# A change to a kernel

A Trainium2 kernel in raw Bass. Each change is traced through the code before it is run; then its result is given, and at the end why.

## The kernel

This version passes the check below. Parts that the changes do not touch are left out, as marked.

~~~python
import numpy as np
import concourse.bass as bass
from concourse import mybir
from contextlib import ExitStack
def gnn_ffn_kernel(nc, x, src, dst, edge_weight, gnn_w, gnn_b, wg, bg, w1, b1, w2, b2, out):
    f32 = mybir.dt.float32
    i32 = mybir.dt.int32
    ALU = mybir.AluOpType
    ACT = mybir.ActivationFunctionType
    AX = mybir.AxisListType
    ds = bass.ds
    P = 128
    N, D = x.shape
    E = src.shape[0]
    NX, H = w1.shape[0], w1.shape[2]
    HOPS = gnn_w.shape[0] // D - 1
    TOPK = 2
    KD = D // P
    KH = H // P
    NT = -(-N // P)
    TAIL = N - (NT - 1) * P
    G = 7
    NG = NT // G
    assert NG * G == NT and KD == 2 and HOPS == 3
    ET = -(-E // P)
    U = 8
    IT = -(-(ET + NT - 1) // U)
    CH = -(-IT * U // P)
    NP = CH * P
    EFULL = E // P
    EREST = E - EFULL * P
    assert EREST > 0 and IT % 2 == 0
    FT = -(-(TOPK * N + NX * (P - 1)) // P)
    FT += FT % 2
    FROWS = FT * P
    DUMMY = TOPK * P
    EPS = 1e-5
    FAR = float(NT * P - 1)
    edges_d = nc.dram_tensor("edge_rows", (NP, 3 * P), i32, kind="Internal").ap()
    pairwin_d = nc.dram_tensor("pair_window", (NP,), i32, kind="Internal").ap()
    table_d = [nc.dram_tensor(f"hop_table_{h}", (NT * P, D), f32, kind="Internal").ap() for h in range(HOPS)]
    xe_d = nc.dram_tensor("expert_rows", (FROWS + P * TOPK, D), f32, kind="Internal").ap()
    ye_d = nc.dram_tensor("expert_out", (FROWS + P * TOPK, D), f32, kind="Internal").ap()
    ctx = ExitStack()
    with ctx:
        def sb(name, shape, dt=f32):
            return ctx.enter_context(nc.sbuf_tensor(name, shape, dt))
        def sem(name):
            return ctx.enter_context(nc.semaphore(name))
        acc0 = sb("acc0", [P, NT, D])
        acc1 = sb("acc1", [P, NT * D])
        acc2 = sb("acc2", [P, NT * D])
        accs = [acc1[:, :].rearrange("p (n d) -> p n d", d=D), acc2[:, :].rearrange("p (n d) -> p n d", d=D), acc0]
# ... lines 54 to 58 left out
        b2_sb = acc2[:, KH * NX * D:KH * NX * D + NX * D]
        tables = sb("tables", [P, 3 * NP])
        src_t = tables[:, 0:NP].bitcast(i32)
        rel_t = tables[:, NP:2 * NP]
        wgt_t = tables[:, 2 * NP:3 * NP]
        work = sb("work", [P, 7680])
        wlin = work[:, 0:KD * 4 * D].rearrange("p (k m) -> p k m", k=KD)
        xn = work[:, 2048:2048 + G * D].rearrange("p (g d) -> p g d", g=G)
        xnT = work[:, 3840:3840 + G * D].rearrange("p (g k t) -> p g k t", g=G, k=KD)
        t3 = work[:, 5632:5632 + G * D].rearrange("p (g d) -> p g d", g=G)
        rows = work[:, 0:U * D].rearrange("p (u d) -> p u d", u=U)
        place = work[:, 2048:2048 + U * P].rearrange("p (u n) -> p u n", u=U)
        pairwin = work[0:1, 5632:5632 + NP].bitcast(i32)
        RT = NT * NX
        score = tables[:, 0:RT].rearrange("p (n e) -> p n e", e=NX)
        eq = tables[:, RT:2 * RT].rearrange("p (n e) -> p n e", e=NX)
        hot1 = tables[:, 2 * RT:3 * RT].rearrange("p (n e) -> p n e", e=NX)
        hot2 = tables[:, 3 * RT:4 * RT].rearrange("p (n e) -> p n e", e=NX)
        mask = tables[:, 4 * RT:5 * RT]
        mask3 = mask.rearrange("p (n e) -> p n e", e=NX)
        rank = tables[:, 5 * RT:6 * RT].rearrange("p (n e) -> p n e", e=NX)
        total = tables[:, 6 * RT:7 * RT].rearrange("p (e n) -> p e n", e=NX)
        incl = tables[:, 7 * RT:8 * RT].rearrange("p (e n) -> p e n", e=NX)
        excl = tables[:, 8 * RT:9 * RT].rearrange("p (e n) -> p e n", e=NX)
        xs = work[:, 0:2 * D].rearrange("p (j d) -> p j d", j=2)
        xsT = work[:, 512:512 + 2 * D].rearrange("p (j k t) -> p j k t", j=2, k=KD)
        hid = work[:, 1024:1024 + 2 * H].rearrange("p (j m) -> p j m", j=2)
        act_ = work[:, 2048:2048 + 2 * H].rearrange("p (j m) -> p j m", j=2)
        actT = work[:, 3072:3072 + 2 * H].rearrange("p (j k t) -> p j k t", j=2, k=KH)
        ys = work[:, 4096:4096 + 2 * D].rearrange("p (j d) -> p j d", j=2)
        y1 = work[:, 0:G * D].rearrange("p (g d) -> p g d", g=G)
        y2 = work[:, 2048:2048 + G * D].rearrange("p (g d) -> p g d", g=G)
        ident = sb("ident", [P, P])
# ... lines 92 to 97 left out
        col_f = sb("col_f", [P, P])
# ... lines 99 to 106 left out
        bias_b = sb("bias_b", [P, D])
        wg_sb = sb("wg_sb", [P, KD, NX])
        bg_b = sb("bg_b", [P, NX])
# ... lines 110 to 119 left out
        idx_g = sb("idx_g", [P, 2, U], i32)
# ... lines 121 to 123 left out
        moments = sb("moments", [P, NT, 2])
        std = sb("std", [P, G])
        rstd = sb("rstd", [P, NT])
# ... lines 127 to 135 left out
        ps = ctx.enter_context(nc.psum_tensor("ps", [P, 8, 512], f32))
# ... lines 137 to 147 left out
        s_winout = sem("pair_windows_stored")
        s_winin = sem("pair_windows_loaded")
# ... lines 150 to 161 left out
        s_xn = sem("xn_ready")
        s_xnps = sem("xn_transposed")
        s_xnT = sem("xnT_ready")
        s_lin = sem("products_ready")
        s_takenA = sem("products_taken_by_scalar")
        s_takenV = sem("products_taken_by_vector")
        s_t3 = sem("table_rows_staged")
        s_t3free = sem("table_rows_free")
        s_t3out = sem("table_rows_written")
        s_t1 = sem("second_sums_started")
        s_bias = sem("bias_added")
        s_idx = sem("gather_indices_ready")
        s_rows = [sem(f"rows_gathered_{j}") for j in range(U)]
        s_place = sem("placement_ready")
        s_pair = sem("pair_products")
        s_acc = sem("pair_accumulated")
        s_tabout = sem("hop_table_written")
# ... lines 179 to 204 left out
        PAIRS = IT * U
        def load_registers(eng, name, count, source):
            regs = [eng.alloc_register(f"{name}_{k}") for k in range(count)]
            eng.load(regs, source)
            return regs
        block = ctx.enter_context(nc.Block())
        @block.sync
        def _(sp):
            full = (NT - 1) * P
            sp.dma_start(acc0[:, 0:NT - 1, :], x[0:full, :].rearrange("(n p) d -> p n d", p=P)).then_inc(s_x, 16)
            sp.wait_ge(s_xpad, 1)
            sp.dma_start(acc0[0:TAIL, NT - 1, :], x[full:N, :]).then_inc(s_x, 16)
            for k in range(HOPS + 1):
                sp.dma_start(wlin[:, :, (HOPS - k) * D:(HOPS - k + 1) * D],
                             gnn_w[k * D:(k + 1) * D, :].rearrange("(h p) c -> p h c", p=P)).then_inc(s_wlin, 16)
            sp.dma_start(bias_b[:, :], gnn_b.rearrange("(a n) -> a n", a=1).broadcast_to([P, D])).then_inc(s_small, 16)
            sp.dma_start(bg_b[:, :], bg.rearrange("(a n) -> a n", a=1).broadcast_to([P, NX])).then_inc(s_small, 16)
            sp.dma_start(wg_sb[:, :, :], wg.rearrange("(h p) c -> p h c", p=P)).then_inc(s_small, 16)
            sp.wait_ge(s_tile, 1)
            with nc.allow_non_contiguous_dma(reason="one value of each pair"):
                sp.dma_start(pairwin_d.rearrange("(c p) -> p c", p=P), win_i[:, :]).then_inc(s_winout, 16)
            sp.wait_ge(s_cst, 1)
            ZC = 14
            zrows = xe_d.shape[0]
            zt = zrows // P
            for a in range(0, zt, ZC):
                b = min(zt, a + ZC)
                sp.dma_start(xe_d[a * P:b * P, :].rearrange("(n p) d -> p n d", p=P),
                             zeros[:, :].unsqueeze(1).broadcast_to([P, b - a, D])).then_inc(s_zero, 16)
            sp.dma_start(ye_d[FROWS:FROWS + DUMMY, :].rearrange("(n p) d -> p n d", p=P),
                         zeros[:, :].unsqueeze(1).broadcast_to([P, TOPK, D])).then_inc(s_yzero, 16)
            with sp.Fori(0, NG) as i:
                sp.wait_ge(s_t3, i * G + G)
                sp.dma_start(table_d[0].rearrange("(n p) d -> p n d", p=P)[:, ds(i * G, G), :], t3).then_inc(s_t3out, 16)
                sp.wait_ge(s_t3out, i * 16 + 16)
                sp.sem_inc(s_t3free, 1)
            sp.wait_ge(s_winout, 16)
            sp.dma_start(pairwin, pairwin_d.rearrange("(a n) -> a n", a=1)).then_inc(s_winin, 16)
            for h in range(HOPS - 1):
                sp.wait_ge(s_acc, U + (h + 1) * PAIRS)
                sp.dma_start(table_d[h + 1].rearrange("(n p) d -> p n d", p=P), accs[h]).then_inc(s_tabout, 16)
                sp.wait_ge(s_tabout, 16 * (h + 1))
                if h == 0:
                    for k in range(KD):
                        sp.dma_start(w1_sb[:, k, :].rearrange("p (e m) -> p e m", e=NX),
                                     w1[:, k * P:(k + 1) * P, :].rearrange("e p m -> p e m")).then_inc(s_w, 16)
# ... lines 251 to 256 left out
            sp.wait_ge(s_disp, 16 * TOPK * NT)
            sp.dma_start(xs[:, 0, :], xe_d[0:P, :]).then_inc(s_xs[0], 16)
            with sp.Fori(0, FT // 2) as i:
                for j in range(2):
                    sp.wait_ge(s_xsps, i * 2 + (2 + j))
                    sp.dma_start(xs[:, (1 + j) % 2, :], xe_d[ds((i * 2 + (1 + j)) * P, P), :]).then_inc(s_xs[(1 + j) % 2], 16)
            with sp.Fori(0, NG - 1) as i:
                sp.wait_ge(s_add2, i * G + 2 * G)
                sp.dma_start(out[0:(NG - 1) * G * P, :].rearrange("(n p) d -> p n d", p=P)[:, ds(i * G, G), :],
                             acc0[:, ds(i * G, G), :]).then_inc(s_out, 16)
            sp.wait_ge(s_add2, NT + G)
            sp.dma_start(out[(NG - 1) * G * P:(NT - 1) * P, :].rearrange("(n p) d -> p n d", p=P),
                         acc0[:, (NG - 1) * G:NT - 1, :]).then_inc(s_out, 16)
            sp.dma_start(out[(NT - 1) * P:N, :], acc0[0:TAIL, NT - 1, :]).then_inc(s_out, 16)
            sp.wait_ge(s_out, 16 * (NG + 1))
        @block.gpsimd
        def _(pool):
            def hold(semaphore, value):
                pool.wait_ge(semaphore, value)
                pool.sem_inc(s_held, 1)
# ... lines 277 to 281 left out
            pool.memset(ones[:, :], 1.0).then_inc(s_cst, 1)
            pool.memset(ident[:, :], 0.0).then_inc(s_cst, 1)
            pool.memset(eps_t[:, :], EPS).then_inc(s_cst, 1)
            pool.wait_ge(s_cst, 8)
# ... lines 286 to 294 left out
            for h in range(HOPS):
                if h == 0:
                    pool.wait_ge(s_table, 3 * CH)
                    pool.wait_ge(s_t3out, 16 * NG)
                else:
                    pool.wait_ge(s_tabout, 16 * h)
                with pool.Fori(0, IT // 2) as i:
                    for b in range(2):
                        for j in range(U):
                            if j % 2 == 0:
                                hold(s_pair, i * (2 * U) + (h * PAIRS + b * U + j + 2))
                            if j == 0:
                                pool.tensor_copy(idx_g[:, b, :], src_t[:, ds(i * (2 * U) + b * U, U)]).then_inc(s_idx, 1)
                                hold(s_idx, i * 2 + (h * IT + b + 1))
                            pool.indirect_dma_start(out=rows[:, j, :], out_offset=None, in_=table_d[h][:, :],
                                                    in_offset=bass.IndirectOffsetOnAxis(ap=idx_g[:, b, j:j + 1], axis=0)).then_inc(s_rows[j], 16)
            pool.wait_ge(s_zero, 16 * ZERO_DMAS)
            with pool.Fori(0, NG) as i:
                hold(s_didx, i + 1)
                for j in range(G):
                    hold(s_xn, i * G + (2 * NT + j + 1))
                    for k in range(TOPK):
                        pool.indirect_dma_start(out=xe_d[:, :],
                                                out_offset=bass.IndirectOffsetOnAxis(ap=idx_s[:, k, j:j + 1], axis=0),
                                                in_=xn[:, j, :], in_offset=None).then_inc(s_disp, 16)
                pool.wait_ge(s_disp, i * (16 * TOPK * G) + 16 * TOPK * G)
                pool.sem_inc(s_dispfree, 1)
# ... lines 322 to 345 left out
        def _(act):
# ... lines 347 to 357 left out
                act.dma_start(last_i[:, :], edges_d[:, 2 * P - 1:2 * P].rearrange("(c p) a -> p (c a)", p=P)).then_inc(s_last, 16)
            for c in range(CH):
                act.wait_ge(s_tabps, 3 * c + 3)
                for k, t in enumerate((src_t, rel_t, wgt_t)):
                    act.activation(t[:, c * P:(c + 1) * P], ps[:, c % 2, k * P:(k + 1) * P], ACT.Copy).then_inc(s_table, 1)
            act.sem_inc(s_xnT, G)
            act.sem_inc(s_takenA, 1)
            act.sem_inc(s_t3free, 1)
            def xnT_copies(i, first_tile, after):
                act.wait_ge(s_mom, i + (first_tile // G + 1))
                act.activation(std[:, :], moments[:, ds(i * G, G), 1], ACT.Sqrt, bias=eps_t[:, :]).then_inc(s_std, 1)
                for j in range(G + 1):
                    if j >= 2 and after is not None:
                        after(i, j - 2)
                    if j == G:
                        break
                    act.wait_ge(s_xnps, i * G + (first_tile + G + j + 1))
                    act.wait_ge(s_lin, i * G + (first_tile + j + 1))
                    act.activation(xnT[:, j, :, :], ps[:, j % 4, 0:D].rearrange("p (k t) -> p k t", k=KD),
                                   ACT.Copy).then_inc(s_xnT, 1)
                if after is not None:
                    after(i, G - 1)
            def take(i, j):
                act.wait_ge(s_lin, i * G + (G + j + 1))
                if j == 0:
                    act.wait_ge(s_t3free, i + 1)
                act.activation(t3[:, j, :], ps[:, 4 + 2 * (j % 2), 0:D], ACT.Copy).then_inc(s_t3, 1)
                act.activation(accs[0][:, ds(i * G + j, 1), :].squeeze(1), ps[:, 4 + 2 * (j % 2), D:2 * D], ACT.Copy).then_inc(s_takenA, 1)
            with act.Fori(0, NG) as i:
                xnT_copies(i, 0, take)
            with act.Fori(0, NG) as i:
                xnT_copies(i, NT, None)
            act.sem_inc(s_xsT, 2)
            act.sem_inc(s_act, 2)
            act.sem_inc(s_actT, 2)
            def copy_xT(s, j):
                act.wait_ge(s_xsps, s + 3)
                act.wait_ge(s_h, s + 1)
                act.activation(xsT[:, j, :, :], ps[:, j, 0:D].rearrange("p (k t) -> p k t", k=KD), ACT.Copy).then_inc(s_xsT, 1)
            def gelu(s, j):
                act.wait_ge(s_hb, s + 3)
                act.wait_ge(s_actps, s + 1)
                act.activation(act_[:, j, :], hid[:, j, :], ACT.Gelu).then_inc(s_act, 1)
            def copy_actT(s, j):
                act.wait_ge(s_actps, s + 3)
                act.wait_ge(s_y, s + 1)
                act.activation(actT[:, j, :, :], ps[:, 4 + j, :].rearrange("p (k t) -> p k t", k=KH), ACT.Copy).then_inc(s_actT, 1)
            copy_xT(0, 0)
            copy_xT(1, 1)
# ... lines 407 to 419 left out
        def _(dve):
            chained = [0]
            def chain(ins):
                chained[0] += 1
                ins.then_inc(s_v, 1)
                dve.wait_ge(s_v, chained[0])
            dve.memset(acc0[:, NT - 1, :], 0.0).then_inc(s_xpad, 1)
            dve.wait_ge(s_cst, 10)
            dve.tensor_copy(col_f[:, :], col_i[:, :]).then_inc(s_vc, 1)
            dve.tensor_copy(pair_f[:, :], pair_i[:, :]).then_inc(s_vc, 1)
            dve.wait_ge(s_vc, 2)
            dve.tensor_scalar(win_f[:, :], col_f[:, 0:NT], 1.0, None, ALU.add).then_inc(s_vc, 1)
            dve.tensor_scalar(edge_f[:, :], col_f[:, 0:NT], float(P), float(P), ALU.mult, ALU.add).then_inc(s_vc, 1)
            dve.tensor_scalar(rev_f[:, :], col_f[:, 0:NX], -1.0, float(NX), ALU.mult, ALU.add).then_inc(s_vc, 1)
            dve.tensor_scalar(valid[:, :], pair_f[:, 0:1], float(TAIL), None, ALU.is_lt).then_inc(s_vc, 1)
            dve.wait_ge(s_vc, 6)
            for k in range(TOPK):
# ... lines 437 to 439 left out
            for c in range(CH):
                dve.tensor_scalar(passed[:, c, :], edge_f[:, 0:NT - 1], last_f[:, c:c + 1], None, ALU.is_gt).then_inc(s_passed, 1)
            dve.wait_ge(s_first, 1)
            chain(dve.tensor_tensor(first[:, :], ps[:, 0, 0:NT - 1], win_f[:, 0:NT - 1], ALU.add))
# ... lines 444 to 449 left out
            dve.tensor_copy(tile_i[:, :], tile_f[:, :]).then_inc(s_tile, 1)
            dve.wait_ge(s_stage, 16 * CH)
            for c in range(CH):
                dve.tensor_copy(stagef[:, c, 0:P], stage[:, c, 0:P]).then_inc(s_stagef, 1)
                dve.tensor_scalar(stagef[:, c, P:2 * P], stage[:, c, P:2 * P], win128[:, c:c + 1], None,
                                  ALU.subtract).then_inc(s_stagef, 1)
            dve.sem_inc(s_takenV, 1)
            def norm(i, first_tile):
                for j in range(G):
                    dve.bn_stats(stats[:, j, :], acc0[:, ds(i * G + j, 1), :].squeeze(1)).then_inc(s_stats, 1)
                dve.wait_ge(s_stats, i * G + (first_tile + G))
                dve.sem_inc(s_statsheld, 1)
                for j in range(G):
                    dve.bn_aggr(moments_g[:, j, :], stats[:, j, :]).then_inc(s_momg, 1)
                dve.wait_ge(s_momg, i * G + (first_tile + G))
                dve.tensor_copy(moments[:, ds(i * G, G), :], moments_g[:, :, :]).then_inc(s_mom, 1)
                dve.wait_ge(s_mom, i + (first_tile // G + 1))
                dve.wait_ge(s_std, i + (first_tile // G + 1))
                dve.reciprocal(rstd[:, ds(i * G, G)], std[:, :]).then_inc(s_rstd, 1)
                dve.wait_ge(s_rstd, i + (first_tile // G + 1))
            def centre(i, j):
                dve.tensor_scalar(xn[:, j, :], acc0[:, ds(i * G + j, 1), :].squeeze(1), moments[:, ds(i * G + j, 1), 0],
                                  rstd[:, ds(i * G + j, 1)], ALU.subtract, ALU.mult).then_inc(s_xn, 1)
            dve.wait_ge(s_x, 32)
            dve.wait_ge(s_small, 48)
            dve.wait_ge(s_table, 3 * CH)
            with dve.Fori(0, NG) as i:
                norm(i, 0)
                for j in range(G):
                    dve.wait_ge(s_xnps, i * G + (j + 1))
                    centre(i, j)
                dve.wait_ge(s_xn, i * G + G)
                for j in range(G):
                    node = acc0[:, ds(i * G + j, 1), :].squeeze(1)
                    dve.tensor_tensor(node, node, bias_b[:, :], ALU.add).then_inc(s_bias, 1)
                for j in range(G):
                    node = acc0[:, ds(i * G + j, 1), :].squeeze(1)
                    dve.wait_ge(s_lin, i * G + (G + j + 1))
                    dve.wait_ge(s_bias, i * G + (j + 1))
                    dve.tensor_copy(accs[1][:, ds(i * G + j, 1), :].squeeze(1), ps[:, 5 + 2 * (j % 2), 0:D]).then_inc(s_t1, 1)
                    dve.tensor_tensor(node, node, ps[:, 5 + 2 * (j % 2), D:2 * D], ALU.add).then_inc(s_takenV, 1)
            dve.wait_ge(s_winin, 16)
            dve.wait_ge(s_takenA, 1 + NT)
            dve.wait_ge(s_takenV, 1 + NT)
            dve.wait_ge(s_t1, NT)
            dve.sem_inc(s_acc, U)
            for h in range(HOPS):
                with dve.Fori(0, IT) as i:
                    regs = load_registers(dve, f"window_{h}", U, pairwin[0:1, ds(i * U, U)])
                    wins = [dve.snap(r, min_val=0, max_val=NT - 1) for r in regs]
                    for j in range(U):
                        dve.wait_ge(s_pair, i * U + (h * PAIRS + j + 1))
                        dve.tensor_scalar(place[:, j, :], col_f[:, :], rel_t[:, ds(i * U + j, 1)], wgt_t[:, ds(i * U + j, 1)],
                                          ALU.is_equal, ALU.mult).then_inc(s_place, 1)
                    for j in range(U):
                        dve.wait_ge(s_pair, i * U + (h * PAIRS + U + j + 1))
                        dve.wait_ge(s_acc, i * U + (h * PAIRS + U + j))
                        window = accs[h][:, ds(wins[j], 1), :].squeeze(1)
                        dve.tensor_tensor(window, window, ps[:, j, 0:D], ALU.add).then_inc(s_acc, 1)
            dve.wait_ge(s_acc, U + HOPS * PAIRS)
            with dve.Fori(0, NG) as i:
                norm(i, NT)
                for j in range(G):
                    dve.wait_ge(s_xnps, i * G + (NT + j + 1))
                    centre(i, j)
                for j in range(G):
                    dve.wait_ge(s_lin, i * G + (NT + G + j + 1))
                    dve.tensor_tensor(score[:, ds(i * G + j, 1), :].squeeze(1), ps[:, 4 + 2 * (j % 2), 0:NX], bg_b[:, :],
                                      ALU.add).then_inc(s_takenV, 1)
            dve.wait_ge(s_takenV, 1 + 2 * NT)
            rev3 = rev_f[:, :].unsqueeze(1).broadcast_to([P, NT, NX])
            def wide(a):
                return a.unsqueeze(2).broadcast_to([P, NT, NX])
            for k, hot in enumerate((hot1, hot2)):
                chain(dve.tensor_reduce(best[:, 2 * k, :], score, AX.X, ALU.max))
                chain(dve.tensor_tensor(eq, score, wide(best[:, 2 * k, :]), ALU.is_equal))
# ... lines 526 to 530 left out
            chain(dve.tensor_tensor(mask3, hot1, hot2, ALU.add))
            dve.tensor_scalar(mask3[:, NT - 1, :], mask3[:, NT - 1, :], valid[:, 0:1], None, ALU.mult).then_inc(s_mask, 1)
            dve.wait_ge(s_rank, 2)
            chain(dve.tensor_copy(rank, ps[:, 0, 0:RT].rearrange("p (n e) -> p n e", e=NX)))
# ... lines 535 to 568 left out
            def bias_hidden(s, j, e):
                dve.wait_ge(s_h, s + 3)
                dve.wait_ge(s_act, s + 1)
                dve.tensor_tensor(hid[:, j, :], ps[:, 2 + j, :], b1_sb[:, ds(e * H, H)], ALU.add).then_inc(s_hb, 1)
            def bias_out(s, j, e):
                dve.wait_ge(s_y, s + 3)
                dve.wait_ge(s_ysfree, s + 1)
                dve.tensor_tensor(ys[:, j, :], ps[:, 6 + j, 0:D], b2_sb[:, ds(e * D, D)], ALU.add).then_inc(s_yb, 1)
            def experts(s, count, name):
                regs = load_registers(dve, name, count, owner_i[0:1, ds(s, count)])
                return [dve.snap(r, min_val=0, max_val=NX - 1) for r in regs]
# ... lines 580 to 592 left out
            with dve.Fori(0, NG) as i:
# ... lines 594 to 597 left out
                for j in range(G):
                    node = acc0[:, ds(i * G + j, 1), :].squeeze(1)
                    dve.wait_ge(s_add1, i * G + (j + 1))
                    dve.tensor_tensor(node, node, y2[:, j, :], ALU.add).then_inc(s_add2, 1)
        @block.tensor
        def _(pe):
            pe.wait_ge(s_cst, 10)
            for c in range(CH):
                pe.wait_ge(s_passed, c + 1)
                last = pe.matmul(ps[:, 0, 0:NT - 1], ones[:, :], passed[:, c, :], start=(c == 0), stop=(c == CH - 1))
            last.then_inc(s_first, 1)
            pe.wait_ge(s_tile, 1)
            for c in range(CH):
# ... lines 611 to 613 left out
                for k in range(3):
                    a = stage[:, c, 2 * P:3 * P].bitcast(f32) if k == 2 else stagef[:, c, k * P:(k + 1) * P]
                    pe.transpose(ps[:, c % 2, k * P:(k + 1) * P], a, ident[:, :]).then_inc(s_tabps, 1)
            pe.wait_ge(s_table, 3 * CH)
            pe.sem_inc(s_xnps, G)
            pe.sem_inc(s_lin, G)
            def turn_nodes(i, first_tile, j):
                if j < G:
                    pe.wait_ge(s_xn, i * G + (first_tile + j + 1))
                    pe.wait_ge(s_xnT, i * G + (first_tile + G - 2 + j))
                    for k in range(KD):
                        last = pe.transpose(ps[:, j % 4, k * P:(k + 1) * P],
                                            xn[:, j, k * P:(k + 1) * P], ident[:, :])
                    last.then_inc(s_xnps, 1)
            pe.wait_ge(s_wlin, 16 * (HOPS + 1))
            with pe.Fori(0, NG) as i:
                turn_nodes(i, 0, 0)
                for j in range(G):
                    turn_nodes(i, 0, j + 1)
                    pe.wait_ge(s_xnT, i * G + (G + j + 1))
                    pe.wait_ge(s_takenA, i * G + max(j, 1))
                    pe.wait_ge(s_takenV, i * G + max(j, 1))
                    for b in range(2):
                        for k in range(KD):
                            last = pe.matmul(ps[:, 4 + 2 * (j % 2) + b, :], xnT[:, j, k, :], wlin[:, k, b * 2 * D:(b + 1) * 2 * D],
                                             start=(k == 0), stop=(k == KD - 1))
                    last.then_inc(s_lin, 1)
            pe.wait_ge(s_takenA, 1 + NT)
            pe.wait_ge(s_takenV, 1 + NT)
            pe.sem_inc(s_pair, U)
            for h in range(HOPS):
                with pe.Fori(0, IT) as i:
                    for j in range(U):
                        pe.wait_ge(s_rows[j], i * 16 + (h * IT * 16 + 16))
                        pe.wait_ge(s_place, i * U + (h * PAIRS + j + 1))
                        pe.wait_ge(s_acc, i * U + (h * PAIRS + j + 1))
                        pe.matmul(ps[:, j, 0:D], place[:, j, :], rows[:, j, :], start=True, stop=True).then_inc(s_pair, 1)
            with pe.Fori(0, NG) as i:
                turn_nodes(i, NT, 0)
                for j in range(G):
                    turn_nodes(i, NT, j + 1)
                    pe.wait_ge(s_xnT, i * G + (NT + G + j + 1))
                    pe.wait_ge(s_takenV, i * G + (NT + max(j, 1)))
                    for k in range(KD):
                        last = pe.matmul(ps[:, 4 + 2 * (j % 2), 0:NX], xnT[:, j, k, :], wg_sb[:, k, :],
                                         start=(k == 0), stop=(k == KD - 1))
                    last.then_inc(s_lin, 1)
            pe.wait_ge(s_mask, 1)
            pe.matmul(ps[:, 0, 0:RT], below[:, :], mask, start=True, stop=True).then_inc(s_rank, 1)
            pe.matmul(ps[:, 1, 0:RT], ones[:, :], mask, start=True, stop=True).then_inc(s_rank, 1)
            pe.wait_ge(s_route, 1)
            pe.wait_ge(s_w, 16 * (KD + KH + 2))
            for s_ in (s_xsps, s_h, s_actps, s_y):
                pe.sem_inc(s_, 2)
            def turn_x(s, j, loads):
                pe.wait_ge(s_xs[j], loads)
                pe.wait_ge(s_xsT, s + 1)
                for k in range(KD):
                    last = pe.transpose(ps[:, j, k * P:(k + 1) * P], xs[:, j, k * P:(k + 1) * P], ident[:, :])
                last.then_inc(s_xsps, 1)
            def hidden(s, j, e):
                pe.wait_ge(s_xsT, s + 3)
                pe.wait_ge(s_hb, s + 1)
                for k in range(KD):
                    last = pe.matmul(ps[:, 2 + j, :], xsT[:, j, k, :], w1_sb[:, k, ds(e * H, H)], start=(k == 0), stop=(k == KD - 1))
                last.then_inc(s_h, 1)
            def turn_act(s, j):
                pe.wait_ge(s_act, s + 3)
                pe.wait_ge(s_actT, s + 1)
                for k in range(KH):
                    last = pe.transpose(ps[:, 4 + j, k * P:(k + 1) * P], act_[:, j, k * P:(k + 1) * P], ident[:, :])
                last.then_inc(s_actps, 1)
            def down(s, j, e):
                pe.wait_ge(s_actT, s + 3)
                pe.wait_ge(s_yb, s + 1)
                for k in range(KH):
                    last = pe.matmul(ps[:, 6 + j, 0:D], actT[:, j, k, :], w2_sb[:, k, ds(e * D, D)], start=(k == 0), stop=(k == KH - 1))
                last.then_inc(s_y, 1)
            def experts(s, count, name):
                regs = load_registers(pe, name, count, owner_i[0:1, ds(s, count)])
                return [pe.snap(r, min_val=0, max_val=NX - 1) for r in regs]
# ... lines 695 to 713 left out
EDGE_DMAS = 12
ZERO_DMAS = 8
_INS = ['x', 'src', 'dst', 'edge_weight', 'L0_gnn_shared_weight', 'L0_gnn_output_bias', 'L0_ffn_Wg', 'L0_ffn_bg',
        'L0_ffn_W1', 'L0_ffn_b1', 'L0_ffn_W2', 'L0_ffn_b2']
_OUTS = [((6250, 256), 'float32')]
def kernel(**inputs):
# ... lines 720 to 725 left out
    for name in _INS:
        a = _np.ascontiguousarray(inputs[name])
        arrays[f"in_{name}_dram"] = a
        args.append(nc.dram_tensor(f"in_{name}_dram", a.shape, _mybir.dt.from_np(a.dtype), kind="ExternalInput").ap())
    for i, (shape, dtype) in enumerate(_OUTS):
        dt = _mybir.dt.from_np(_np.dtype(dtype))
        args.append(nc.dram_tensor(f"out_{i}_dram", shape, dt, kind="ExternalOutput").ap())
# ... lines 733 to 736 left out
~~~

## The check

Each version is built for the chip and then run in the instruction-level simulator with its race detector on. The run must end, and the outputs must be finite and agree with the reference within bounds. A version can fail by a data race, a semaphore race, a deadlock, NaN or inf, wrong values, a read of memory that it has not written, or a refusal by the build. The simulator fills memory that was never written with NaN and refuses most reads of bytes that still belong to an earlier tile.

## Change 1, to the kernel above

~~~diff
--- before.py
+++ after.py
@@ -25,6 +25,7 @@
     ET = -(-E // P)
     U = 8
     IT = -(-(ET + NT - 1) // U)
+    A = 4
     CH = -(-IT * U // P)
     NP = CH * P
     EFULL = E // P
@@ -62,10 +63,12 @@
         rel_t = tables[:, NP:2 * NP]
         wgt_t = tables[:, 2 * NP:3 * NP]
         work = sb("work", [P, 7680])
-        wlin = work[:, 0:KD * 4 * D].rearrange("p (k m) -> p k m", k=KD)
-        xn = work[:, 2048:2048 + G * D].rearrange("p (g d) -> p g d", g=G)
-        xnT = work[:, 3840:3840 + G * D].rearrange("p (g k t) -> p g k t", g=G, k=KD)
-        t3 = work[:, 5632:5632 + G * D].rearrange("p (g d) -> p g d", g=G)
+        xn = work[:, 0:G * D].rearrange("p (g d) -> p g d", g=G)
+        xnT_first = acc1[:, 7168:7168 + G * D].rearrange("p (g k t) -> p g k t", g=G, k=KD)
+        xnT_gate = work[:, 2048:2048 + G * D].rearrange("p (g k t) -> p g k t", g=G, k=KD)
+        wlin = work[:, 3072:3072 + KD * 4 * D].rearrange("p (k m) -> p k m", k=KD)
+        xn1 = work[:, 5120:5120 + D]
+        xnT1 = work[:, 5376:5376 + D].rearrange("p (k t) -> p k t", k=KD)
         rows = work[:, 0:U * D].rearrange("p (u d) -> p u d", u=U)
         place = work[:, 2048:2048 + U * P].rearrange("p (u n) -> p u n", u=U)
         pairwin = work[0:1, 5632:5632 + NP].bitcast(i32)
@@ -80,7 +83,7 @@
         total = tables[:, 6 * RT:7 * RT].rearrange("p (e n) -> p e n", e=NX)
         incl = tables[:, 7 * RT:8 * RT].rearrange("p (e n) -> p e n", e=NX)
         excl = tables[:, 8 * RT:9 * RT].rearrange("p (e n) -> p e n", e=NX)
-        xs = work[:, 0:2 * D].rearrange("p (j d) -> p j d", j=2)
+        xs = work[:, 5120:5120 + 2 * D].rearrange("p (j d) -> p j d", j=2)
         xsT = work[:, 512:512 + 2 * D].rearrange("p (j k t) -> p j k t", j=2, k=KD)
         hid = work[:, 1024:1024 + 2 * H].rearrange("p (j m) -> p j m", j=2)
         act_ = work[:, 2048:2048 + 2 * H].rearrange("p (j m) -> p j m", j=2)
@@ -165,11 +168,14 @@
         s_lin = sem("products_ready")
         s_takenA = sem("products_taken_by_scalar")
         s_takenV = sem("products_taken_by_vector")
-        s_t3 = sem("table_rows_staged")
-        s_t3free = sem("table_rows_free")
         s_t3out = sem("table_rows_written")
-        s_t1 = sem("second_sums_started")
-        s_bias = sem("bias_added")
+        s_cleared = sem("first_sum_cleared")
+        s_nxn = sem("node_xn_ready")
+        s_nps = sem("node_transposed")
+        s_nxT = sem("node_xnT_ready")
+        s_nlin = sem("node_products_ready")
+        s_nbias = sem("node_bias_added")
+        s_ntaken = sem("node_products_taken")
         s_idx = sem("gather_indices_ready")
         s_rows = [sem(f"rows_gathered_{j}") for j in range(U)]
         s_place = sem("placement_ready")
@@ -223,6 +229,8 @@
             sp.wait_ge(s_tile, 1)
             with nc.allow_non_contiguous_dma(reason="one value of each pair"):
                 sp.dma_start(pairwin_d.rearrange("(c p) -> p c", p=P), win_i[:, :]).then_inc(s_winout, 16)
+            sp.wait_ge(s_winout, 16)
+            sp.dma_start(pairwin, pairwin_d.rearrange("(a n) -> a n", a=1)).then_inc(s_winin, 16)
             sp.wait_ge(s_cst, 1)
             ZC = 14
             zrows = xe_d.shape[0]
@@ -234,14 +242,13 @@
             sp.dma_start(ye_d[FROWS:FROWS + DUMMY, :].rearrange("(n p) d -> p n d", p=P),
                          zeros[:, :].unsqueeze(1).broadcast_to([P, TOPK, D])).then_inc(s_yzero, 16)
             with sp.Fori(0, NG) as i:
-                sp.wait_ge(s_t3, i * G + G)
-                sp.dma_start(table_d[0].rearrange("(n p) d -> p n d", p=P)[:, ds(i * G, G), :], t3).then_inc(s_t3out, 16)
-                sp.wait_ge(s_t3out, i * 16 + 16)
-                sp.sem_inc(s_t3free, 1)
-            sp.wait_ge(s_winout, 16)
-            sp.dma_start(pairwin, pairwin_d.rearrange("(a n) -> a n", a=1)).then_inc(s_winin, 16)
+                sp.wait_ge(s_takenA, i * G + 2 * G)
+                sp.dma_start(table_d[0].rearrange("(n p) d -> p n d", p=P)[:, ds(i * G, G), :],
+                             accs[1][:, ds(i * G, G), :]).then_inc(s_t3out, 16)
             for h in range(HOPS - 1):
-                sp.wait_ge(s_acc, U + (h + 1) * PAIRS)
+                sp.wait_ge(s_acc, A + (h + 1) * PAIRS)
+                if h == 0:
+                    sp.wait_ge(s_ntaken, NT)
                 sp.dma_start(table_d[h + 1].rearrange("(n p) d -> p n d", p=P), accs[h]).then_inc(s_tabout, 16)
                 sp.wait_ge(s_tabout, 16 * (h + 1))
                 if h == 0:
@@ -304,7 +311,6 @@
                             if j % 2 == 0:
                                 hold(s_pair, i * (2 * U) + (h * PAIRS + b * U + j + 2))
                             if j == 0:
-                                pool.tensor_copy(idx_g[:, b, :], src_t[:, ds(i * (2 * U) + b * U, U)]).then_inc(s_idx, 1)
                                 hold(s_idx, i * 2 + (h * IT + b + 1))
                             pool.indirect_dma_start(out=rows[:, j, :], out_offset=None, in_=table_d[h][:, :],
                                                     in_offset=bass.IndirectOffsetOnAxis(ap=idx_g[:, b, j:j + 1], axis=0)).then_inc(s_rows[j], 16)
@@ -361,9 +367,8 @@
                 for k, t in enumerate((src_t, rel_t, wgt_t)):
                     act.activation(t[:, c * P:(c + 1) * P], ps[:, c % 2, k * P:(k + 1) * P], ACT.Copy).then_inc(s_table, 1)
             act.sem_inc(s_xnT, G)
-            act.sem_inc(s_takenA, 1)
-            act.sem_inc(s_t3free, 1)
-            def xnT_copies(i, first_tile, after):
+            act.sem_inc(s_takenA, G)
+            def xnT_copies(i, first_tile, xnT, after):
                 act.wait_ge(s_mom, i + (first_tile // G + 1))
                 act.activation(std[:, :], moments[:, ds(i * G, G), 1], ACT.Sqrt, bias=eps_t[:, :]).then_inc(s_std, 1)
                 for j in range(G + 1):
@@ -379,14 +384,32 @@
                     after(i, G - 1)
             def take(i, j):
                 act.wait_ge(s_lin, i * G + (G + j + 1))
-                if j == 0:
-                    act.wait_ge(s_t3free, i + 1)
-                act.activation(t3[:, j, :], ps[:, 4 + 2 * (j % 2), 0:D], ACT.Copy).then_inc(s_t3, 1)
-                act.activation(accs[0][:, ds(i * G + j, 1), :].squeeze(1), ps[:, 4 + 2 * (j % 2), D:2 * D], ACT.Copy).then_inc(s_takenA, 1)
+                act.activation(accs[1][:, ds(i * G + j, 1), :].squeeze(1), ps[:, 4 + j % 4, 0:D], ACT.Copy).then_inc(s_takenA, 1)
             with act.Fori(0, NG) as i:
-                xnT_copies(i, 0, take)
+                xnT_copies(i, 0, xnT_first, take)
+            def indices(i, h):
+                for b in range(2):
+                    act.wait_ge(s_pair, i * (2 * U) + (h * PAIRS + b * U))
+                    act.activation(idx_g[:, b, :], src_t[:, ds(i * (2 * U) + b * U, U)], ACT.Copy).then_inc(s_idx, 1)
+            for h in range(HOPS):
+                if h == 0:
+                    for b in range(2):
+                        act.activation(idx_g[:, b, :], src_t[:, b * U:(b + 1) * U], ACT.Copy).then_inc(s_idx, 1)
+                    act.wait_ge(s_nps, 1)
+                    act.activation(xnT1, ps[:, 4, 0:D].rearrange("p (k t) -> p k t", k=KD), ACT.Copy).then_inc(s_nxT, 1)
+                    with act.Fori(1, NT) as n:
+                        indices(n * 2 - 1, 0)
+                        indices(n * 2, 0)
+                        act.wait_ge(s_nps, n + 1)
+                        act.wait_ge(s_nlin, n)
+                        act.activation(xnT1, ps[:, 4, 0:D].rearrange("p (k t) -> p k t", k=KD), ACT.Copy).then_inc(s_nxT, 1)
+                    with act.Fori(2 * NT - 1, IT // 2) as i:
+                        indices(i, 0)
+                else:
+                    with act.Fori(0, IT // 2) as i:
+                        indices(i, h)
             with act.Fori(0, NG) as i:
-                xnT_copies(i, NT, None)
+                xnT_copies(i, NT, xnT_gate, None)
             act.sem_inc(s_xsT, 2)
             act.sem_inc(s_act, 2)
             act.sem_inc(s_actT, 2)
@@ -453,7 +476,7 @@
                 dve.tensor_copy(stagef[:, c, 0:P], stage[:, c, 0:P]).then_inc(s_stagef, 1)
                 dve.tensor_scalar(stagef[:, c, P:2 * P], stage[:, c, P:2 * P], win128[:, c:c + 1], None,
                                   ALU.subtract).then_inc(s_stagef, 1)
-            dve.sem_inc(s_takenV, 1)
+            dve.sem_inc(s_takenV, G)
             def norm(i, first_tile):
                 for j in range(G):
                     dve.bn_stats(stats[:, j, :], acc0[:, ds(i * G + j, 1), :].squeeze(1)).then_inc(s_stats, 1)
@@ -478,35 +501,53 @@
                 for j in range(G):
                     dve.wait_ge(s_xnps, i * G + (j + 1))
                     centre(i, j)
-                dve.wait_ge(s_xn, i * G + G)
-                for j in range(G):
-                    node = acc0[:, ds(i * G + j, 1), :].squeeze(1)
-                    dve.tensor_tensor(node, node, bias_b[:, :], ALU.add).then_inc(s_bias, 1)
-                for j in range(G):
-                    node = acc0[:, ds(i * G + j, 1), :].squeeze(1)
-                    dve.wait_ge(s_lin, i * G + (G + j + 1))
-                    dve.wait_ge(s_bias, i * G + (j + 1))
-                    dve.tensor_copy(accs[1][:, ds(i * G + j, 1), :].squeeze(1), ps[:, 5 + 2 * (j % 2), 0:D]).then_inc(s_t1, 1)
-                    dve.tensor_tensor(node, node, ps[:, 5 + 2 * (j % 2), D:2 * D], ALU.add).then_inc(s_takenV, 1)
+            dve.wait_ge(s_lin, G + NT)
+            dve.memset(acc1[:, :], 0.0).then_inc(s_cleared, 1)
             dve.wait_ge(s_winin, 16)
-            dve.wait_ge(s_takenA, 1 + NT)
-            dve.wait_ge(s_takenV, 1 + NT)
-            dve.wait_ge(s_t1, NT)
-            dve.sem_inc(s_acc, U)
+            dve.sem_inc(s_acc, A)
+            dve.sem_inc(s_place, U)
+            def pairs(i, h):
+                regs = load_registers(dve, f"window_{h}_{next(uses)}", U, pairwin[0:1, ds(i * U, U)])
+                wins = [dve.snap(r, min_val=0, max_val=NT - 1) for r in regs]
+                for j in range(U):
+                    dve.wait_ge(s_pair, i * U + (h * PAIRS + j + 1))
+                    dve.tensor_scalar(place[:, j, :], col_f[:, :], rel_t[:, ds(i * U + j, 1)], wgt_t[:, ds(i * U + j, 1)],
+                                      ALU.is_equal, ALU.mult).then_inc(s_place, 1)
+                for j in range(U):
+                    dve.wait_ge(s_pair, i * U + (h * PAIRS + U + j + 1))
+                    dve.wait_ge(s_acc, i * U + (h * PAIRS + A + j))
+                    window = accs[h][:, ds(wins[j], 1), :].squeeze(1)
+                    dve.tensor_tensor(window, window, ps[:, j % A, 0:D], ALU.add).then_inc(s_acc, 1)
+            def node_centre(n):
+                dve.tensor_scalar(xn1, acc0[:, ds(n, 1), :].squeeze(1), moments[:, ds(n, 1), 0],
+                                  rstd[:, ds(n, 1)], ALU.subtract, ALU.mult).then_inc(s_nxn, 1)
+            def node_sums(n):
+                node = acc0[:, ds(n, 1), :].squeeze(1)
+                dve.wait_ge(s_nxn, n + 1)
+                dve.tensor_tensor(node, node, bias_b[:, :], ALU.add).then_inc(s_nbias, 1)
+                dve.wait_ge(s_nlin, n + 1)
+                window = accs[0][:, ds(n, 1), :].squeeze(1)
+                dve.tensor_tensor(window, window, ps[:, 5, 0:D], ALU.add).then_inc(s_nbias, 1)
+                dve.tensor_copy(accs[1][:, ds(n, 1), :].squeeze(1), ps[:, 5, D:2 * D]).then_inc(s_nbias, 1)
+                dve.wait_ge(s_nbias, n * 3 + 3)
+                dve.tensor_tensor(node, node, ps[:, 6, 0:D], ALU.add).then_inc(s_ntaken, 1)
+            uses = iter(range(100))
+            dve.wait_ge(s_cleared, 1)
             for h in range(HOPS):
-                with dve.Fori(0, IT) as i:
-                    regs = load_registers(dve, f"window_{h}", U, pairwin[0:1, ds(i * U, U)])
-                    wins = [dve.snap(r, min_val=0, max_val=NT - 1) for r in regs]
-                    for j in range(U):
-                        dve.wait_ge(s_pair, i * U + (h * PAIRS + j + 1))
-                        dve.tensor_scalar(place[:, j, :], col_f[:, :], rel_t[:, ds(i * U + j, 1)], wgt_t[:, ds(i * U + j, 1)],
-                                          ALU.is_equal, ALU.mult).then_inc(s_place, 1)
-                    for j in range(U):
-                        dve.wait_ge(s_pair, i * U + (h * PAIRS + U + j + 1))
-                        dve.wait_ge(s_acc, i * U + (h * PAIRS + U + j))
-                        window = accs[h][:, ds(wins[j], 1), :].squeeze(1)
-                        dve.tensor_tensor(window, window, ps[:, j, 0:D], ALU.add).then_inc(s_acc, 1)
-            dve.wait_ge(s_acc, U + HOPS * PAIRS)
+                if h == 0:
+                    dve.wait_ge(s_t3out, 16 * NG)
+                    with dve.Fori(0, NT) as n:
+                        node_centre(n)
+                        with dve.Fori(0, 4) as k:
+                            pairs(n * 4 + k, 0)
+                        node_sums(n)
+                    with dve.Fori(4 * NT, IT) as i:
+                        pairs(i, 0)
+                    dve.wait_ge(s_ntaken, NT)
+                else:
+                    with dve.Fori(0, IT) as i:
+                        pairs(i, h)
+            dve.wait_ge(s_acc, A + HOPS * PAIRS)
             with dve.Fori(0, NG) as i:
                 norm(i, NT)
                 for j in range(G):
@@ -514,9 +555,9 @@
                     centre(i, j)
                 for j in range(G):
                     dve.wait_ge(s_lin, i * G + (NT + G + j + 1))
-                    dve.tensor_tensor(score[:, ds(i * G + j, 1), :].squeeze(1), ps[:, 4 + 2 * (j % 2), 0:NX], bg_b[:, :],
+                    dve.tensor_tensor(score[:, ds(i * G + j, 1), :].squeeze(1), ps[:, 4 + j % 4, 0:NX], bg_b[:, :],
                                       ALU.add).then_inc(s_takenV, 1)
-            dve.wait_ge(s_takenV, 1 + 2 * NT)
+            dve.wait_ge(s_takenV, G + NT)
             rev3 = rev_f[:, :].unsqueeze(1).broadcast_to([P, NT, NX])
             def wide(a):
                 return a.unsqueeze(2).broadcast_to([P, NT, NX])
@@ -631,31 +672,47 @@
                 for j in range(G):
                     turn_nodes(i, 0, j + 1)
                     pe.wait_ge(s_xnT, i * G + (G + j + 1))
-                    pe.wait_ge(s_takenA, i * G + max(j, 1))
-                    pe.wait_ge(s_takenV, i * G + max(j, 1))
-                    for b in range(2):
+                    pe.wait_ge(s_takenA, i * G + (G - 2 + j))
+                    for k in range(KD):
+                        last = pe.matmul(ps[:, 4 + j % 4, 0:D], xnT_first[:, j, k, :], wlin[:, k, 0:D],
+                                         start=(k == 0), stop=(k == KD - 1))
+                    last.then_inc(s_lin, 1)
+            pe.wait_ge(s_takenA, G + NT)
+            pe.sem_inc(s_pair, U)
+            def pairs(i, h):
+                for j in range(U):
+                    pe.wait_ge(s_rows[j], i * 16 + (h * IT * 16 + 16))
+                    pe.wait_ge(s_place, i * U + (h * PAIRS + U + j + 1))
+                    pe.wait_ge(s_acc, i * U + (h * PAIRS + j + 1))
+                    pe.matmul(ps[:, j % A, 0:D], place[:, j, :], rows[:, j, :], start=True, stop=True).then_inc(s_pair, 1)
+            for h in range(HOPS):
+                if h == 0:
+                    with pe.Fori(0, NT) as n:
+                        pe.wait_ge(s_nxn, n + 1)
                         for k in range(KD):
-                            last = pe.matmul(ps[:, 4 + 2 * (j % 2) + b, :], xnT[:, j, k, :], wlin[:, k, b * 2 * D:(b + 1) * 2 * D],
-                                             start=(k == 0), stop=(k == KD - 1))
-                    last.then_inc(s_lin, 1)
-            pe.wait_ge(s_takenA, 1 + NT)
-            pe.wait_ge(s_takenV, 1 + NT)
-            pe.sem_inc(s_pair, U)
-            for h in range(HOPS):
-                with pe.Fori(0, IT) as i:
-                    for j in range(U):
-                        pe.wait_ge(s_rows[j], i * 16 + (h * IT * 16 + 16))
-                        pe.wait_ge(s_place, i * U + (h * PAIRS + j + 1))
-                        pe.wait_ge(s_acc, i * U + (h * PAIRS + j + 1))
-                        pe.matmul(ps[:, j, 0:D], place[:, j, :], rows[:, j, :], start=True, stop=True).then_inc(s_pair, 1)
+                            last = pe.transpose(ps[:, 4, k * P:(k + 1) * P], xn1[:, k * P:(k + 1) * P], ident[:, :])
+                        last.then_inc(s_nps, 1)
+                        with pe.Fori(0, 4) as k4:
+                            pairs(n * 4 + k4, 0)
+                        pe.wait_ge(s_nxT, n + 1)
+                        for b, (lo, hi) in enumerate(((D, 3 * D), (3 * D, 4 * D))):
+                            for k in range(KD):
+                                last = pe.matmul(ps[:, 5 + b, 0:hi - lo], xnT1[:, k, :], wlin[:, k, lo:hi],
+                                                 start=(k == 0), stop=(k == KD - 1))
+                        last.then_inc(s_nlin, 1)
+                    with pe.Fori(4 * NT, IT) as i:
+                        pairs(i, 0)
+                else:
+                    with pe.Fori(0, IT) as i:
+                        pairs(i, h)
             with pe.Fori(0, NG) as i:
                 turn_nodes(i, NT, 0)
                 for j in range(G):
                     turn_nodes(i, NT, j + 1)
                     pe.wait_ge(s_xnT, i * G + (NT + G + j + 1))
-                    pe.wait_ge(s_takenV, i * G + (NT + max(j, 1)))
+                    pe.wait_ge(s_takenV, i * G + (G - 2 + j))
                     for k in range(KD):
-                        last = pe.matmul(ps[:, 4 + 2 * (j % 2), 0:NX], xnT[:, j, k, :], wg_sb[:, k, :],
+                        last = pe.matmul(ps[:, 4 + j % 4, 0:NX], xnT_gate[:, j, k, :], wg_sb[:, k, :],
                                          start=(k == 0), stop=(k == KD - 1))
                     last.then_inc(s_lin, 1)
             pe.wait_ge(s_mask, 1)
~~~

### Trace

1. The hunks in order.
   - `A = 4` is added as the PSUM bank ring for pairs.
   - `work` is laid out again: xn 0..1792, xnT_gate 2048..3840, wlin 3072..5120, xn1 5120..5376, xnT1 5376..5632. xnT_first is acc1 7168..8960, and t3 is gone.
   - xs moves to 5120..5632.
   - Semaphores: s_t3, s_t3free, s_t1 and s_bias go; s_cleared, s_nxn, s_nps, s_nxT, s_nlin, s_nbias and s_ntaken come.
   - Sync loads `pairwin` early, writes table 0 from `accs[1]`, and waits `s_ntaken`.
   - Pool loses the index copy; Scalar gets it, plus the xnT1 copies and a new `take`.
   - Vector and Tensor run the other linear products node by node inside hop 0, and the pair banks become `j % A`.
   - The gate loop uses banks `4 + j % 4`.

2. Sizes. x is 6250 x 256, so NT=49, NG=7 and TAIL=106. E is not printed; four pair iterations per node need IT at least 196. With 1664 pair slots, for example, pairwin would end at 5632+1664=7296, below 7680. Growth of named buffers is nil, so no space sum is needed. The definitions of `stage`, `stagef` and `w1_sb` are left out, so their aliases are not judged.

3. Can phase one overwrite a product bank? Tensor waits `s_takenA >= i*G + (G-2+j)` with seed G, so takes through tile t-3 are done. Tile 7 uses bank 4, last used by tile 4: it waits 12, which is 5 takes, so tile 4 is taken. Tile 9 uses bank 6, last used by tile 6: 7 takes are there. Tile 11 uses bank 4 after tile 7: 9 takes. The last tile, 48 (j=6, bank 6), follows tile 44 and has 46 takes. This closes; the gate loop has the same arithmetic with s_takenV.

4. xn and xnT reuse. `centre` waits s_xnps t+1 with seed 7, so the previous group's transpose is done. The xnT_first copy waits s_lin t+1 with seed 7, so the previous product is done. `dve.wait_ge(s_lin, G + NT)` precedes the memset of acc1, and `s_cleared` precedes any window add. Rows (0..2048) overlap xn, but the gathers wait `s_t3out` 112, which follows every take. wlin starts at 3072, where place ends. These close.

5. Is the early `pairwin` overwritten? The new xn, wlin, xn1, xnT1, rows and place all end at or below 5632. The load follows the wait on s_winout. Closed on the printed lines.

6. Indices on Scalar. For iteration `it`, the wait is s_pair >= it*8 with seed 8, so iterations through it-2 are done, and so are their gathers from that half of idx_g. `it` 0 and 1 need no wait. ScalarE computes in FP32, and node numbers below 6250 are exact. src_t was written by Scalar itself; its completion was seen by Vector (`s_table`) before s_mom, which Scalar waits. Closed.

7. Can the loops deadlock? Node 0: Vector centres, Tensor transposes to bank 4, Scalar copies xnT1. Pairs of iterations 0 and 1 have indices. Scalar n=1 then gives iterations 2 to 5, of which iteration 5 needs pairs through 3, which Tensor can finish. It then waits s_nps 2, which Tensor does after nlin 1, whose xnT1 is already copied. Middle n=24: indices(47) and (48) give iterations 94..97; 97 needs pairs through 95, the end of Tensor's node 23. Last n=48: indices through pair-of-iterations 96; the following Fori starts at 97 and gives 194 and 195, which Tensor's node 48 needs. No cycle appears.

8. Pair ring. Tensor waits s_acc >= idx+1 with seed 4, so pair idx-4 was added, the same bank. s_place is seeded 8 and waited at 8+idx+1. Vector's place write waits for the prior read. This closes for banks and for place. Bank 4 is rewritten only after nxT; bank 5 only after s_nxn of the next node, which follows the waited s_nbias. The bank 6 read increments s_ntaken, and Vector is a strict FIFO with later increments, several of them waited by Tensor, ahead of the next write.

9. Do the Vector writes to `accs[0]` stay ordered? `pairs` waits `s_acc >= i*U + (h*PAIRS + A + j)` before each window add, so each add sees all earlier ones complete. After its last add nothing waits. Then `node_sums(n)` waits `s_nxn` n+1 (older), issues the bias add, waits `s_nlin` n+1, and does `tensor_tensor(window, window, ps[:, 5, 0:D])` on tile n of the same accumulator.

10. Does s_nlin imply the last adds? For n=0 the last pair is index 31. Tensor's matmul for it waits s_acc >= 32, which with seed 4 is 28 adds: pairs 0..27. The nlin matmuls then wait only s_nxT, which depends on s_nps. Thus pairs 28, 29, 30 and 31 are not shown complete to Vector by that route. Vector itself, before adding pair 31, waited s_acc >= 35, so pairs 28..30 are complete. Pair 31 alone remains: no wait reaches s_acc 36 before the node add.

11. Do the bytes coincide? Pairs walk windows in order, and there are about ET+NT-1 pairs over 49 windows. IT of at least 196 gives about 32 or more per window, so pair 31 probably lies in window 0, which is the tile node_sums(0) reads and writes. For n=1, pair 63 lies probably in window 1, tile 1 again. Late nodes may drift behind. The overlap is probably met at the first node.

12. Does queue order close it? The Trainium skill's VectorE page states that DRAIN does not make a same-engine read-after-write safe and that a semaphore is what orders it. It also measures one intervening Vector operation as removing the stale read, and the bias add intervenes here. That makes stale values unlikely, but it is no semaphore edge. The other chained writes in this code all have one: s_nbias before the second node add, s_acc inside `pairs`. A detector that wants completion edges sees pair 31's write against the node add's read and write.

13. The reverse side: after node_sums the wait on s_nbias 3n+3 covers the window add and the accs[1] copy, so the next `pairs` is ordered. Table 1's DMA waits s_acc 4+PAIRS and s_ntaken 49, which covers all of acc1. accs[1] is written after s_t3out 112, so after the table-0 reads. The gate phase waits s_acc and s_ntaken. xs at 5120 is loaded after the dispatch, long past xn1 and xnT1. These close.

14. Weighing. Deadlock and bank reuse close by count. The one unclosed order is the last window add of each four-iteration block against node_sums's add to the same accumulator tile, met first at node 0. The forecast is a data race; the remaining doubt is whether the detector takes Vector's own queue order as enough and whether omitted aliases matter.

Verdict before the run: it fails with a data race (chance of passing: 17 in 100).

### Result

The version failed with a data race.

~~~text
RaceCondition: Single-core race (core 0)
READ(acc1) without proper synchronization with prior op WRITE(acc1) which is DVE instruction #294, but this READ is only synchronized with DVE instructions through #293.
Prior Instruction I-1737 : DVE TensorTensor out=[dt.float32@acc1_set:R[DVE_tmp_1742][[12544, 128], [1, 256]]] in=[dt.float32@acc1_set:R[DVE_tmp_1742][[12544, 128], [1, 256]], dt.float32@ps_set+1536:[[4096, 128], [1, 256]]] op=AluOpType.add  update:S[pair_accumulated]++1
Current Instruction I-1751 : DVE TensorTensor out=[dt.float32@acc1_set:R[DVE_tmp_1752][[12544, 128], [1, 256]]] in=[dt.float32@acc1_set:R[DVE_tmp_1752][[12544, 128], [1, 256]], dt.float32@ps_set+2560:[[4096, 128], [1, 256]]] op=AluOpType.add  update:S[node_bias_added]++1
~~~

## Trying a fix

Steps 9 to 11 already found this. I-1737, DVE #294, is the last `pairs` add from bank 3 (`ps_set+1536`); I-1751 is `node_sums`'s read of acc1, adding bank 5 (`+2560`), synchronized only through #293. A wait on `s_acc` for all `4 * U` adds per node is needed.

~~~diff
--- before.py
+++ after.py
@@ -527,4 +527,5 @@
                 dve.tensor_tensor(node, node, bias_b[:, :], ALU.add).then_inc(s_nbias, 1)
                 dve.wait_ge(s_nlin, n + 1)
+                dve.wait_ge(s_acc, n * (4 * U) + (A + 4 * U))
                 window = accs[0][:, ds(n, 1), :].squeeze(1)
                 dve.tensor_tensor(window, window, ps[:, 5, 0:D], ALU.add).then_inc(s_nbias, 1)
~~~

At node 0 the wait is 36, the seed 4 plus adds 0 to 31; each node adds 32. All counted adds stand earlier in Vector's queue and need nothing from `node_sums(n)`, so no cycle arises. The reverse order already rests on `s_nbias`. No space is used. The remaining risk is a later race hidden by this one, perhaps through omitted aliases or the gate phase; the printed waits seem to close. Chance of passing: 80 in 100.

The patched version passed the check.

The run confirms that one added wait on `s_acc` satisfies the check. It does not show harm without it or the rest of the schedule on a chip, since the patched version was not run on one. The patch cures the fault. It gives up only the overlap of each block's last pair add with the window add, and leaves the bias add before the wait. The printed lines show no second place to mend.

## Why change 1 failed

The deciding rule is in the message and on the Trainium skill's VectorE page: queue order does not make a same-engine read-after-write safe. A wait that shows the completion of the write, or an explicit drain, must come before the read.

In the earlier kernel all products with `wlin` ended before the hops. Scalar filled `accs[0]`, Vector waited `s_takenA` at `1 + NT` before the first pair, and every window add waited for the one before.

On a chip harm is unclear: the page requires the semaphore, yet measured that one intervening Vector operation removes the stale read, and the bias add intervenes. Not run.

The trace in hindsight. Steps 9 and 10 decided it, and their counts hold. Step 11's claim that pair 31 lies in window 0 is a guess from counts, since E and the edge data are not printed; the message confirms that the checker takes the two accesses to conflict. Step 14's doubt whether Vector's own queue order satisfies the detector is settled: it does not. Step 2 left the aliases in left-out lines unjudged, and step 5 closed on the printed lines alone; the patched version shows no further fault under this check.

To carry over. When new Vector work on an accumulator is placed after a loop whose adds each wait only for the previous one, check that a wait counts the loop's last add before the new read.
